# A change to a kernel

A Trainium2 kernel in raw Bass. Each change is traced through the code before it is run; then its result is given, and at the end why.

## The inputs

From the reference program:

~~~python
kernel_name = 'mk_recurrent_d1_jaxref_r8_9fa15f'
~~~

The reference program's inputs, by name, type and shape:

~~~text
L0_attn_x: float32 [8, 256, 128]
L0_attn_rms_w: float32 [128]
L0_attn_in_W: float32 [128, 512]
L0_attn_in_b: float32 [512]
L0_attn_conv_w: float32 [256, 4]
L0_attn_conv_b: float32 [256]
L0_attn_A_log: float32 [256, 16]
L0_attn_dbc_W: float32 [256, 48]
L0_attn_dbc_b: float32 [48]
L0_attn_dup_W: float32 [16, 256]
L0_attn_dup_b: float32 [256]
L0_attn_out_W: float32 [256, 128]
L0_attn_out_b: float32 [128]
L0_ffn_Wqkv: float32 [6, 128, 3072]
L0_ffn_q_scale: float32 [6, 64]
L0_ffn_k_scale: float32 [6, 64]
L0_ffn_Wo: float32 [6, 1024, 128]
L0_ffn_ln_g: float32 [6, 128]
L0_ffn_ln_b: float32 [6, 128]
L0_ffn_W1: float32 [6, 128, 682]
L0_ffn_b1: float32 [6, 682]
L0_ffn_W2: float32 [6, 341, 128]
L0_ffn_b2: float32 [6, 128]
~~~

## The kernel

This version passes the check below. Parts that the changes do not touch are left out, as marked.

~~~python
from contextlib import ExitStack
import numpy as np
import concourse.bass as bass
from concourse import mybir
ALU = mybir.AluOpType
ACT = mybir.ActivationFunctionType
AX_X = mybir.AxisListType.X
F32 = mybir.dt.float32
BF16 = mybir.dt.bfloat16
P = 128
LN_EXP = "natural_log_exp_and_others"
NB, SEQ, DM = 8, 256, 128
TILES = SEQ // P
DEPTH, HEADS, DH, WIN = 6, 16, 64, 32
INNER = HEADS * DH
GROUPS, GH = 4, 4
# ... lines 17 to 19 left out
DI, NST, KC, DTR = 256, 16, 4, 16
DBLK = DI // P
# ... lines 22 to 24 left out
MVEC = 10 + DBLK * KC
NVEC = 9
BSTEP = 6
LAST = STEPS - 1
LAST_B = STEPS - BSTEP
LAST_Z = 16 * (STEPS // BSTEP - 1)
NAB = 9
NREP = 4
NH = 9
ZSUM = 4
# ... lines 35 to 42 stand in the diff
X_ORDER = [("values_out", 3, 1, 1), ("scores", 0, 0, 1), ("scores", 1, 0, 1), ("values_out", 0, 0, 1),
           ("scores", 2, 0, 1), ("values_out", 1, 0, 1), ("scores", 3, 0, 1), ("values_out", 2, 0, 1)]
M_ORDER = [("z_x", 0, -2, 6), ("z_out", 0, 9, 6), ("z_dbc", 0, 1, 6), ("z_dup", 0, 1, 6), ("z_g", 0, 4, 6),
# ... lines 46 to 50 left out
    last, before = None, {}
# ... lines 52 to 59 left out
before = ("turn_p", 3, LAST - 1)
# ... lines 61 to 63 left out
    before = (kind, n, LAST)
# ... lines 65 to 69 left out
class Memory:
    def __init__(self, nc, ctx):
        self.nc, self.ctx = nc, ctx
    def sb(self, name, shape, dt=F32):
        return self.ctx.enter_context(self.nc.sbuf_tensor(name, shape, dt))
    def sem(self, name):
        return self.ctx.enter_context(self.nc.semaphore(name))
class Kept:
    def __init__(self, nc, ctx, t):
        m = Memory(nc, ctx)
        self.ident = m.sb("ident", [P, P])
        self.XT = m.sb("XT", [P, NB, SEQ + 1])
        self.ST = m.sb("ST", [P, NB, SEQ])
        self.HT = m.sb("HT", [P, NB, SEQ])
        self.wqkv = m.sb("wqkv", [P, 3 * INNER])
        self.wo = m.sb("wo", [P, 2 * GROUPS, DM])
        self.w1 = m.sb("w1", [P, 2, 2 * FFI])
        self.w2 = m.sb("w2", [P, 2, 3, DM])
        self.rot = m.sb("rot", [P, 2, TILES, 2, DH])
        self.vecs = m.sb("vecs", [P, DEPTH, NVEC])
        self.qks = m.sb("qks", [P, 2, 2, DH])
        self.stage = m.sb("stage", [P, SEQ])
        self.inW = m.sb("inW", [P, 2 * DI])
# ... lines 93 to 96 left out
        self.Aneg = m.sb("Aneg", [P, DBLK * NST])
        self.ysel = m.sb("ysel", [P, 2, WIN])
        mvec = m.sb("mvec", [P, MVEC])
        self.mvec = mvec
# ... lines 101 to 109 stand in the diff
        self.CONST_IN = 16 * len(self.consts)
def load_qkv(sp, t, k, l, piece):
    w = t["Wqkv"][l]
    c = piece * 512
    if piece < GROUPS:
        dst = k.wqkv[:, c:c + 512].rearrange("p (c n) -> p c n", c=2)
        src = w[:, 0:2 * INNER].rearrange("p (c g n) -> p c g n", c=2, g=GROUPS)[:, :, piece, :]
    else:
        dst, src = k.wqkv[:, c:c + 512], w[:, c:c + 512]
    sp.dma_start(dst, src).then_inc(k.wq_in[piece], 16)
def load_wo(sp, t, k, l):
    sp.dma_start(k.wo[:], t["Wo"][l].rearrange("(c p) n -> p c n", p=P)).then_inc(k.wo_in, 16)
def load_ff(sp, t, k, l):
    sp.dma_start(k.w1[:, l % 2], t["W1"][l]).then_inc(k.w1_in, 16)
    sp.dma_start(k.w2[:, l % 2, 0:2, :], t["W2"][l][0:2 * P, :].rearrange("(c p) n -> p c n", p=P)).then_inc(k.w2_in, 16)
    sp.dma_start(k.w2[0:FFI - 2 * P, l % 2, 2, :], t["W2"][l][2 * P:FFI, :]).then_inc(k.w2_in, 16)
def load_qks(sp, t, k, l):
    for n, name in enumerate(("q_scale", "k_scale")):
# ... lines 128 to 152 stand in the diff
        ]
        SMALL_IN = 16 * len(loads)
# ... lines 155 to 166 stand in the diff
            load_ff(sp, t, k, 0)
        @block.gpsimd
        def _(pool):
# ... lines 170 to 211 stand in the diff
            def link(ins):
# ... lines 213 to 245 stand in the diff
                link(dve.tensor_tensor(k.edge[:, :, 2 - n], k.edge[:, :, 3 - n], k.cvw[:, :, n], ALU.add))
            link(dve.tensor_tensor(k.cvbe[:], k.edge[:, :, 0], k.cvw[:, :, KC - 1], ALU.add))
            link(dve.tensor_tensor(k.cvbe[:], k.cvbe[:], k.inb[:, 0:DBLK], ALU.mult))
            link(dve.tensor_tensor(k.cvbe[:], k.cvbe[:], k.cvb, ALU.add))
# ... lines 250 to 255 stand in the diff
        R = (R2[:, 0], R2[:, 1])
# ... lines 257 to 267 stand in the diff
        XV = m.sb("XV", [P, 2, 2, TILES, P])
        AB = m.sb("AB", [P, NAB, 512])
        ssq = m.sb("ssq", [P, 64])
        ssc = m.sb("ssc", [P, 64])
        lnq = m.sb("lnq", [P, 64])
        yq = m.sb("yq", [P, 64])
# ... lines 274 to 281 stand in the diff
        Pb = m.sb("Pb", [P, 2, 8, 2 * WIN])
        PT = m.sb("PT", [P, 2, GH, P])
        OT = m.sb("OT", [P, 2 * GROUPS, 2, SEQ])
        xc = m.sb("xc", [P, 2, SEQ])
# ... lines 286 to 293 stand in the diff
        se = m.sb("se", [P, DBLK, SEQ])
        dbc = m.sb("dbc", [DTR + 2 * NST, SEQ])
        BC = m.sb("BC", [P, 2, 2, SEQ])
        du = m.sb("du", [P, 2, DBLK, SEQ])
# ... lines 298 to 307 stand in the diff
        g_full, a_full, w2_full = m.sem("g_full"), m.sem("a_full"), m.sem("w2_full")
        sq_done, qkT_done, exp_done = m.sem("sq_done"), m.sem("qkT_done"), m.sem("exp_done")
        PT_done, OT_done, v_copied = m.sem("PT_done"), m.sem("OT_done"), m.sem("v_copied")
        yq_done, sqx_done, yv_done, ge_done = m.sem("yq_done"), m.sem("sqx_done"), m.sem("yv_done"), m.sem("ge_done")
        mul_done, ss_done, ssc_done, rinv_done = m.sem("mul_done"), m.sem("ss_done"), m.sem("ssc_done"), m.sem("rinv_done")
        sub_done, den_done, ra_done, xc_done = m.sem("sub_done"), m.sem("den_done"), m.sem("ra_done"), m.sem("xc_done")
        xn_done, gate_done, rf_done = m.sem("xn_done"), m.sem("gate_done"), m.sem("rf_done")
        rs_done, nm_done, pn_done = m.sem("rs_done"), m.sem("nm_done"), m.sem("pn_done")
        dve_link, act_link = m.sem("dve_link"), m.sem("act_link")
        bc_in, tap_done, xs_done = m.sem("bc_in"), m.sem("tap_done"), m.sem("xs_done")
        rep_in = [m.sem(f"rep_in{n}") for n in range(NREP)]
        zx_full, zg_full, zd_full, zu_full = m.sem("zx_full"), m.sem("zg_full"), m.sem("zd_full"), m.sem("zu_full")
        zo_full, zy_full = m.sem("zo_full"), m.sem("zy_full")
        g_copied, dbc_copied, dx_copied = m.sem("g_copied"), m.sem("dbc_copied"), m.sem("dx_copied")
        ln_done, dA_done = m.sem("ln_done"), m.sem("dA_done")
        conv_done, scan_done, yg_done, st_done = m.sem("conv_done"), m.sem("scan_done"), m.sem("yg_done"), m.sem("st_done")
        x1_done, g_done, delta_done = m.sem("x1_done"), m.sem("g_done"), m.sem("delta_done")
# ... lines 325 to 337 stand in the diff
        def xpair(s):
            b = s % NB
            return XT[:, b:b + 2, 0:SEQ]
# ... lines 341 to 343 left out
        def m_free(eng, kind, n, s):
            before = M_BEFORE[kind, n, s]
            if before is not None:
                kind, n, s = before
                b = s // BSTEP
                sem, count = {"z_x": (conv_done, b + 1), "z_g": (g_copied, 2 * b + 2), "z_dbc": (dbc_copied, b + 1),
# ... lines 350 to 375 left out
        SB, OB = X[:, :, 0:SEQ], X[:, :, SEQ:2 * SEQ]
# ... lines 377 to 379 left out
        def _(sp):
            def spread(s, n):
                if not is_step(s):
                    return
                hf, tl = n // 2, n % 2
# ... lines 385 to 393 left out
            def arrange_x(s):
# ... lines 395 to 416 left out
            def other_weights(i):
                l = i // NB
                if i >= NB and i % NB == 0 and l < DEPTH:
                    sp.wait_ge(wo_full, 2 * NB * l)
                    sp.wait_ge(wo_in, 16 * l)
                    load_wo(sp, t, k, l)
                if i >= 0 and i % NB == 4 and l + 1 < DEPTH:
                    if l > 0:
                        sp.wait_ge(w2_full, NB // 2 * l)
# ... lines 426 to 432 stand in the diff
                sp.wait_ge(v_full, 4 * STEPS)
                sp.dma_start(wqkv[:, 0:NB * SEQ].rearrange("p (i n) -> p i n", n=DM),
                             t["x"].rearrange("b (i p) n -> p (b i) n", p=P)).then_inc(gx_in, 16)
            def store(p):
                sp.wait_ge(gadd_done, p + 1)
                sp.dma_start(t["out"].rearrange("b (i p) n -> p (b i) n", p=P)[:, 4 * p:4 * p + 4, :],
                             written(p).rearrange("p (i n) -> p i n", n=DM)).then_inc(stored, 16)
# ... lines 440 to 455 left out
            def replicate(s, n):
# ... lines 457 to 463 left out
                    sp.wait_ge(dA_done, chunks)
                    sp.wait_ge(bu_done, chunks)
                r = ROWS16[n]
# ... lines 467 to 472 stand in the diff
                next_qk(i, 2)
                spread(i, 0)
# ... lines 475 to 509 left out
        def _(pe):
# ... lines 511 to 549 left out
            def turn(s, u):
                if not is_step(s):
                    return
                t_free("turn", u, s)
                pe.wait_ge(nm_done, 8 * s + u + 1)
                for c in range(4):
                    mm = pe.transpose(T[:, c * P:(c + 1) * P], AB[:, (8 * s + u) % NAB, c * P:(c + 1) * P], ident[:])
                mm.then_inc(tr_full, 1)
# ... lines 558 to 676 left out
            def z_x(s):
                if not is_batch(s):
                    return
                m_free(pe, "z_x", 0, s)
                for c in range(DBLK):
                    mm = pe.matmul(M[:, c * SEQ:(c + 1) * SEQ], inW[:, c * P:(c + 1) * P], HT[:, s // BSTEP, :],
                                   start=True, stop=True)
                mm.then_inc(zx_full, 1)
# ... lines 685 to 692 left out
            def z_dbc(s):
# ... lines 694 to 697 left out
                for c in range(DBLK):
                    mm = pe.matmul(M[0:DTR + 2 * NST, 0:SEQ], dbcW[:, c, :], x1s[:, c, :], start=c == 0, stop=c == 1)
                mm.then_inc(zd_full, 1)
            def z_dup(s):
# ... lines 702 to 705 left out
                for c in range(DBLK):
                    mm = pe.matmul(M[:, c * SEQ:(c + 1) * SEQ], dupW[:, c * P:(c + 1) * P], dbc[0:DTR, :],
                                   start=True, stop=True)
                mm.then_inc(zu_full, 1)
            def z_sum(s, n):
# ... lines 711 to 719 left out
                for j in range(ZSUM * n, ZSUM * n + ZSUM):
                    _, rows, half = chunk(j)
                    strip, odd = rows // 2, rows % 2
                    mm = pe.matmul(Y[strip * WIN:(strip + 1) * WIN, :], ysel[:, odd, :],
# ... lines 724 to 726 left out
            def gate_turn(p):
# ... lines 728 to 734 left out
                for j in range(4):
                    mm = pe.transpose((C0, Y)[p % 2][:, j * P:(j + 1) * P], opened(p)[:, j // 2, j % 2 * P:(j % 2 + 1) * P], ident[:])
                mm.then_inc(gt_full, 1)
            def z_out(s):
# ... lines 739 to 741 left out
                m_free(pe, "z_out", 0, s)
                pe.wait_ge(yg_done, b + 1)
# ... lines 744 to 752 stand in the diff
                values_out(i - 1, 3)
                turn(i, 1)
                value(i, 3)
                scores(i, 0)
                turn(i, 2)
# ... lines 758 to 857 left out
        def _(act):
            links = [0]
            def link(ins):
                links[0] += 1
                ins.then_inc(act_link, 1)
                act.wait_ge(act_link, links[0])
            def square(s, u):
                if not is_step(s):
                    return
                n = 8 * s + u
                act.wait_ge(qk_full, n + 1)
                if n >= 2:
                    act.wait_ge(ss_done, n - 1)
                act.activation(sq[:, u % 2, :], R[u % 2][:], ACT.Square).then_inc(sq_done, 1)
            def copy_qk(s, u):
                if not is_step(s):
                    return
                g, tl = u // 2, u % 2
                act.wait_ge(tr_full, 8 * s + u + 1)
                if 4 * s + g >= 2:
                    act.wait_ge(s_full, 4 * s + g - 1)
                act.activation(qkT[:, g % 2, :, WIN + tl * P:WIN + (tl + 1) * P], T.rearrange("p (c t) -> p c t", c=4),
                               ACT.Copy).then_inc(qkT_done, 1)
            def expo(s, g):
                if not is_step(s):
                    return
                act.wait_ge(sub_done, 4 * s + g + 1)
                act.activation(Pb[:, g % 2], Pb[:, g % 2], ACT.Exp, scale=QK_SCALE / 4.0).then_inc(exp_done, 1)
            def copy_p(s, g):
                if not is_step(s):
                    return
                act.wait_ge(pt_full, 4 * s + g + 1)
                if 4 * s + g >= 2:
                    act.wait_ge(o_full, 4 * s + g - 1)
                act.activation(PT[:, g % 2], p_bank(s, g).rearrange("p (k j) -> p k j", j=P), ACT.Copy).then_inc(PT_done, 1)
            def copy_o(s, g):
                if not is_step(s):
                    return
                act.wait_ge(o_full, 4 * s + g + 1)
                if s >= 2:
                    act.wait_ge(wo_full, 4 * (s // 2 - 1) + g + 1)
                act.activation(OT[:, 2 * g:2 * g + 2, s % 2, :].rearrange("p c (t i) -> p t c i", t=TILES),
                               o_bank(s).rearrange("p t (c i) -> p t c i", c=2), ACT.Copy).then_inc(OT_done, 1)
            def copy_v(s, n):
                if not is_step(s):
                    return
                act.wait_ge(v_full, 4 * s + n + 1)
                hf, tl = n // 2, n % 2
                if s >= 1:
# ... lines 907 to 919 stand in the diff
                act.wait_ge(xc_done, s // 2 + 1)
                act.activation(sqx[:], centered(s), ACT.Square).then_inc(sqx_done, 1)
            def guess_v(s):
# ... lines 923 to 927 left out
                act.activation(yv2[:], yv[:], ACT.Square).then_inc(yv_done, 1)
# ... lines 929 to 952 left out
            def z_tap(s):
                if not is_batch(s):
                    return
                b = s // BSTEP
                act.wait_ge(zx_full, b + 1)
                if b > 0:
                    act.wait_ge(delta_done, b)
                for c in range(DBLK):
                    ins = act.activation(x1s[:, c, :], M[:, c * SEQ:(c + 1) * SEQ], ACT.Identity,
                                         scale=cvw[:, c, KC - 1:KC], bias=cvbe[:, c:c + 1])
                ins.then_inc(tap_done, 1)
# ... lines 964 to 1016 left out
            def z_decay(s, j):
# ... lines 1018 to 1020 left out
                r, rows, half = chunk(j)
# ... lines 1022 to 1025 left out
                    act.wait_ge(ra_done, STEPS)
                for c in range(DBLK):
                    col = 16 * c + 2 * rows + half
# ... lines 1029 to 1036 stand in the diff
                copy_qk(i, 1)
                z_decay(i - 6, 8)
                copy_v(i, 2)
# ... lines 1040 to 1145 left out
        def _(dve):
            links = [0]
            def link(ins):
                links[0] += 1
                ins.then_inc(dve_link, 1)
                dve.wait_ge(dve_link, links[0])
            def rotate(s, u):
# ... lines 1153 to 1160 stand in the diff
                for z, dst in ((0, qc), (1, qn)):
                    tab = rt[:, z, u % 2].rearrange("p c (o z d) -> p c o z d", o=1, z=2).broadcast_to([P, 2, GH, 2, DH // 2])
                    src = R[u % 2].rearrange("p (c h z d) -> p c h z d", c=2, h=GH, z=2)
                    out = dst[:, u % 2, :].rearrange("p (c h z d) -> p c h z d", c=2, h=GH, z=2)
                    ins = dve.tensor_tensor(out if z == 0 else out[:, :, :, ::-1, :], src, tab, ALU.mult)
                ins.then_inc(mul_done, 1)
            def sum_squares(s, u):
                if not is_step(s):
                    return
# ... lines 1170 to 1188 stand in the diff
                dve.wait_ge(s_full, 4 * s + g + 1)
                src = SB.rearrange("p o (h j) -> p o h j", h=4)
                link(dve.reduce_max(mx[:].rearrange("p (o h) -> p o h", o=2), src, AX_X))
                if 4 * s + g >= 2:
                    dve.wait_ge(pt_full, 4 * s + g - 1)
                dve.tensor_tensor(Pb[:, g % 2].rearrange("p (o h) j -> p o h j", o=2), src,
                                  mx[:].rearrange("p (o h e) -> p o h e", o=2, e=1).broadcast_to([P, 2, 4, 2 * WIN]),
                                  ALU.subtract).then_inc(sub_done, 1)
            def sum_p(s, g):
                if not is_step(s):
                    return
                dve.wait_ge(exp_done, 4 * s + g + 1)
                if 4 * s + g >= 2:
                    dve.wait_ge(pn_done, 4 * s + g - 1)
                link(dve.reduce_sum(den[:, g % 2, :], Pb[:, g % 2], AX_X))
                dve.reciprocal(rden[:, g % 2, :], den[:, g % 2, :]).then_inc(den_done, 1)
            def res_attention(s):
# ... lines 1206 to 1211 stand in the diff
                if not is_pair(s):
                    return
# ... lines 1214 to 1216 left out
                dve.tensor_tensor(centered(s), xpair(s), c_pair("mean", s), ALU.subtract).then_inc(xc_done, 1)
# ... lines 1218 to 1242 left out
            def z_conv(s):
# ... lines 1244 to 1247 left out
                for n in range(1, KC):
                    for c in range(DBLK):
                        ins = dve.scalar_tensor_tensor(x1s[:, c, n:], M[:, c * SEQ:(c + 1) * SEQ - n],
# ... lines 1251 to 1253 left out
            def z_scan(s, j):
# ... lines 1255 to 1259 left out
                for c in range(DBLK):
                    h = hb[:, n % NH, c, :]
                    ins = dve.tensor_tensor_scan(h, decay_bank(s, j)[:, c * SEQ:(c + 1) * SEQ], h, 0.0, ALU.mult, ALU.add)
# ... lines 1263 to 1271 left out
            def z_hc_last(j):
                _, _, half = chunk(j)
# ... lines 1274 to 1276 left out
            def gate_mul(p):
                dve.wait_ge(gsilu_done, 2 * p + 2)
                dve.wait_ge(st_done, 2 * p + 2)
                dve.tensor_tensor(opened(p), opened(p), ST[:, 2 * p:2 * p + 2, :], ALU.mult).then_inc(gmul_done, 1)
            def gate_add(p):
# ... lines 1282 to 1286 left out
                dve.tensor_tensor(written(p), (C0, Y)[p % 2][:], wqkv[:, p * 512:(p + 1) * 512], ALU.add).then_inc(gadd_done, 1)
            def z_state(s):
                if not is_batch(s):
                    return
# ... lines 1291 to 1299 stand in the diff
                softmax(i, 0)
                z_scan(i - 5, 5)
                z_scan(i - 8, 14)
# ... lines 1303 to 1394 left out
        def _(pool):
            links = [0]
            def link(ins):
                links[0] += 1
                ins.then_inc(pool_link, 1)
                pool.wait_ge(pool_link, links[0])
            def tables(l, tl):
                pool.wait_ge(qks_in, 32 * l + 32)
                for z in range(2):
                    pool.tensor_tensor(rt[:, z, tl], rot[:, z, tl], qks[:, l % 2], ALU.mult).then_inc(rt_done, 1)
            def rotate_sum(s, u):
                if not is_step(s):
                    return
                pool.wait_ge(mul_done, 8 * s + u + 1)
                n = 8 * s + u
                if n >= NAB:
                    pool.wait_ge(tr_full, n - NAB + 1)
                pool.tensor_tensor(AB[:, n % NAB, :], qc[:, u % 2, :], qn[:, u % 2, :], ALU.add).then_inc(rs_done, 1)
                if s % NB == NB - 1 and u >= 6 and s + 1 < STEPS:
                    tables(s // NB + 1, u - 6)
# ... lines 1415 to 1421 stand in the diff
                pool.tensor_tensor(o, o, r, ALU.mult).then_inc(nm_done, 1)
            def normalise_p(s, g):
                if not is_step(s):
                    return
                pool.wait_ge(den_done, 4 * s + g + 1)
                r = rden[:, g % 2, :].rearrange("p (h o) -> p h o", o=1).broadcast_to([P, 8, 2 * WIN])
                pool.tensor_tensor(Pb[:, g % 2], Pb[:, g % 2], r, ALU.mult).then_inc(pn_done, 1)
# ... lines 1429 to 1439 left out
            def z_bu(s, j):
# ... lines 1441 to 1444 left out
                r, _, half = chunk(j)
# ... lines 1446 to 1450 left out
                pool.tensor_tensor(hb[:, n % NH], rep[:, (8 * b + r) % NREP, 1],
                                   BC[:, 0, half:half + 1, :].broadcast_to([P, DBLK, SEQ]), ALU.mult).then_inc(bu_done, 1)
            def z_hc(s, j):
                if not is_batch(s):
                    return
                n = 16 * (s // BSTEP) + j
                _, _, half = chunk(j)
# ... lines 1458 to 1474 stand in the diff
                z_hc(i - 8, 12)
                normalise(i, 2)
                normalise(i, 3)
# ... lines 1478 to 1568 left out
    half = np.arange(0, DH, 2, dtype=f)
# ... lines 1570 to 1575 left out
    scale = np.power(base_scale[None, :], power[:, None]).astype(f)
    scale = np.concatenate([scale, scale], -1)
# ... lines 1578 to 1604 left out
    return np.concatenate([cols(g[n]) for n in ("in_b", "conv_b", "dup_b", "out_b", "rms_w", "conv_w")], 1)
# ... lines 1606 to 1641 left out
~~~

## The check

Each version is built for the chip and then run in the instruction-level simulator with its race detector on. The run must end, and the outputs must be finite and agree with the reference within bounds. A version can fail by a data race, a semaphore race, a deadlock, NaN or inf, wrong values, a read of memory that it has not written, or a refusal by the build. The simulator fills memory that was never written with NaN and refuses most reads of bytes that still belong to an earlier tile.

## Change 1, to the kernel above

~~~diff
--- before.py
+++ after.py
@@ -35,8 +35,9 @@
 ROWS16 = (0, 2, 4, 6, 1, 3, 5, 7)
 BC_IN = 8 * 16
 V_IN = 7 * 16
+FIRST = 1
 FIRST_TO_LAST = range(-2, STEPS + 9)
-STEADY = range(-2, LAST)
+STEADY = range(FIRST, LAST)
 T_ORDER = [("turn", 0, 0, 1), ("turn", 1, 0, 1), ("turn", 2, 0, 1), ("turn", 3, 0, 1), ("turn_p", 0, 0, 1),
            ("turn", 4, 0, 1), ("turn", 5, 0, 1), ("turn_p", 1, 0, 1), ("turn", 6, 0, 1), ("turn", 7, 0, 1),
            ("turn_p", 2, 0, 1), ("turn_p", 3, 0, 1)]
@@ -101,9 +102,17 @@
         self.inb, self.cvb, self.dupb = mvec[:, 0:4], mvec[:, 4:6], mvec[:, 6:8]
         self.outb, self.rmsw = mvec[:, 8:9], mvec[:, 9:10]
         self.cvw = mvec[:, 10:10 + DBLK * KC].rearrange("p (c k) -> p c k", k=KC)
+        self.identb = m.sb("identb", [P, P], BF16)
+        self.maskb = m.sb("maskb", [P, SEQ], BF16)
+        self.mean = m.sb("mean", [P, P])
+        self.rt = m.sb("rt", [P, 2, TILES, 2, DH])
+        self.qkT = m.sb("qkT", [P, 2, 4, WIN + SEQ])
+        self.V = m.sb("V", [P, 4, INNER])
+        self.ebias = m.sb("ebias", [P, 1])
+        self.eps = m.sb("eps", [P, 1])
         self.edge = m.sb("edge", [P, DBLK, KC - 1])
         self.cvbe = m.sb("cvbe", [P, DBLK])
-        self.const_in, self.qks_in = m.sem("const_in"), m.sem("qks_in")
+        self.const_in, self.qks_in, self.st_in = m.sem("const_in"), m.sem("qks_in"), m.sem("st_in")
         self.wq_in = [m.sem(f"wq_in{n}") for n in range(GROUPS + 2)]
         self.wo_in, self.w1_in, self.w2_in = m.sem("wo_in"), m.sem("w1_in"), m.sem("w2_in")
         self.consts = [(self.stage[:], t["c_mask"]), (self.rot[:], t["c_rot"]), (self.vecs[:], t["layer_vecs"])]
@@ -128,25 +137,29 @@
         sp.dma_start(k.qks[:, l % 2, n, :], t[name][l:l + 1, :].partition_broadcast(P)).then_inc(k.qks_in, 16)
 def start_phase(nc, t, k, banks):
     NI = NB * TILES
+    PIECES = 4
+    NP, NH2 = NI // PIECES, NI // 2
     with ExitStack() as ctx:
         m = Memory(nc, ctx)
         xin = m.sb("xin", [P, NI, DM])
         bst = m.sb("bst", [P, NI, 6])
         st2 = m.sb("st2", [P, NI, 2])
-        var = m.sb("var", [P, NI])
-        lnv = m.sb("lnv", [P, NI])
-        guess = m.sb("guess", [P, NI])
-        newt = m.sb("newt", [P, NI])
-        rstd = m.sb("rstd", [P, NI])
+        var = m.sb("var", [P, 2, NI])
+        lnv = m.sb("lnv", [P, 2, NI])
+        guess = m.sb("guess", [P, 2, NI])
+        newt = m.sb("newt", [P, 2, NI])
+        rstd = m.sb("rstd", [P, 2, NI])
         msq = m.sb("msq", [P, NI])
         XN = m.sb("XN", [P, NI, DM])
         HN = m.sb("HN", [P, NI, DM])
-        x_in, small_in, zeroed = m.sem("x_in"), m.sem("small_in"), m.sem("zeroed")
-        link_s, act_s = m.sem("s_link"), m.sem("s_act")
+        x_in = [m.sem(f"x_in{n}") for n in range(PIECES)]
+        ident_in, small_in, zeroed = m.sem("ident_in"), m.sem("small_in"), m.sem("zeroed")
+        link_s, act_s, made = m.sem("s_link"), m.sem("s_act"), m.sem("made")
         var_done, guess_done = m.sem("var_done"), m.sem("guess_done")
-        norm_done, tp_full, tp_copied = m.sem("norm_done"), m.sem("tp_full"), m.sem("tp_copied")
+        xn_norm, hn_norm, tp_full = m.sem("xn_norm"), m.sem("hn_norm"), m.sem("tp_full")
+        xt_copied, ht_copied = m.sem("xt_copied"), [m.sem("ht_act"), m.sem("ht_dve")]
         loads = [
-            (k.ident[:], t["c_ident"]), (k.mvec[:], t["mamba_vecs"]), (k.Aneg[:], t["A_rows"]), (k.inW[:], t["in_W"]),
+            (k.mvec[:], t["mamba_vecs"]), (k.Aneg[:], t["A_rows"]), (k.inW[:], t["in_W"]),
             (k.dbcW[:], t["dbc_W"].rearrange("(c p) n -> p c n", p=P)),
             (k.outW[:], t["out_W"].rearrange("(c p) n -> p c n", p=P)),
             (k.dupW[:], t["dup_W"]), (k.dbcb[:], t["dbc_b"]), (k.ysel[:], t["c_ysel"]),
@@ -155,12 +168,16 @@
         block = ctx.enter_context(nc.Block())
         @block.sync
         def _(sp):
-            sp.dma_start(xin[:], t["x"].rearrange("b (i p) n -> p (b i) n", p=P)).then_inc(x_in, 16)
-            for dst, src in loads:
-                sp.dma_start(dst, src).then_inc(small_in, 16)
+            x = t["x"].rearrange("b (i p) n -> p (b i) n", p=P)
+            for n in range(PIECES):
+                sp.dma_start(xin[:, n * NP:(n + 1) * NP, :], x[:, n * NP:(n + 1) * NP, :]).then_inc(x_in[n], 16)
+                if n == 0:
+                    sp.dma_start(k.ident[:], t["c_ident"]).then_inc(ident_in, 16)
             for dst, src in k.consts:
                 sp.dma_start(dst, src).then_inc(k.const_in, 16)
             load_qks(sp, t, k, 0)
+            for dst, src in loads:
+                sp.dma_start(dst, src).then_inc(small_in, 16)
             for piece in range(GROUPS + 2):
                 load_qkv(sp, t, k, 0, piece)
             load_wo(sp, t, k, 0)
@@ -170,42 +187,63 @@
             pool.memset(k.XT[DH:, :, 0:1], 0.0).then_inc(zeroed, 1)
             pool.wait_ge(zeroed, 1)
             pool.memset(k.XT[0:DH, :, SEQ:], 0.0).then_inc(zeroed, 1)
+            pool.memset(k.mean[:], 1.0 / DM).then_inc(made, 1)
+            pool.memset(k.ebias[:], 8.0 * float(np.log(2.0))).then_inc(made, 1)
+            pool.memset(k.eps[:], 1e-5).then_inc(made, 1)
+            for g in range(2):
+                pool.memset(k.qkT[:, g, :, 0:WIN], 0.0).then_inc(made, 1)
+            pool.wait_ge(made, 5)
+            pool.wait_ge(zeroed, 2)
+            pool.memset(k.V[0:WIN, 0, :], 0.0).then_inc(made, 1)
+            pool.wait_ge(made, 6)
+            pool.wait_ge(k.const_in, k.CONST_IN)
+            pool.wait_ge(k.qks_in, 32)
+            for tl in range(TILES):
+                for z in range(2):
+                    pool.tensor_tensor(k.rt[:, z, tl], k.rot[:, z, tl], k.qks[:, 0], ALU.mult).then_inc(made, 1)
+            pool.wait_ge(made, 6 + 2 * TILES)
         @block.tensor
         def _(pe):
-            pe.wait_ge(small_in, SMALL_IN)
+            pe.wait_ge(ident_in, 16)
             for n in range(8):
-                pe.wait_ge(norm_done, n // 4 + 1)
-                if n >= 2:
-                    pe.wait_ge(tp_copied, n - 1)
+                if n < 4:
+                    pe.wait_ge(xn_norm, n // 2 + 1)
+                else:
+                    pe.wait_ge(hn_norm, (n - 4) // 2 + 1)
+                    pe.wait_ge(xt_copied, n - 3)
                 src = XN if n < 4 else HN
                 for j in range(4):
-                    mm = pe.transpose(banks[n % 2][:, j * P:(j + 1) * P], src[:, 4 * (n % 4) + j, :], k.ident[:])
+                    mm = pe.transpose(banks[n % 4][:, j * P:(j + 1) * P], src[:, 4 * (n % 4) + j, :], k.ident[:])
                 mm.then_inc(tp_full, 1)
         @block.scalar
         def _(act):
             act.preload_act_table_set(LN_EXP)
-            for n in range(2):
-                act.wait_ge(var_done, n + 1)
-                act.activation(lnv[:], var[:], ACT.Ln).then_inc(guess_done, 1)
-                act.wait_ge(guess_done, 2 * n + 1)
-                act.activation(guess[:], lnv[:], ACT.Exp, scale=-0.5).then_inc(guess_done, 1)
+            for q in range(4):
+                z, h = q // 2, q % 2
+                half = slice(h * NH2, (h + 1) * NH2)
+                act.wait_ge(var_done, q + 1)
+                act.activation(lnv[:, z, half], var[:, z, half], ACT.Ln).then_inc(guess_done, 1)
+                act.wait_ge(guess_done, 2 * q + 1)
+                act.activation(guess[:, z, half], lnv[:, z, half], ACT.Exp, scale=-0.5).then_inc(guess_done, 1)
             act.wait_ge(zeroed, 2)
-            for n in range(8):
+            for n in range(4):
                 act.wait_ge(tp_full, n + 1)
-                src = banks[n % 2].rearrange("p (b t) -> p b t", t=SEQ)
-                i = n % 4
-                pair = slice(2 * i, 2 * i + 2)
-                if n < 4:
-                    act.activation(k.XT[0:DH, pair, 0:SEQ], src[0:DH], ACT.Copy)
-                    act.activation(k.XT[DH:, pair, 1:], src[DH:], ACT.Copy)
-                    act.activation(k.ST[:, pair, :], src, ACT.Copy).then_inc(tp_copied, 1)
-                else:
-                    act.activation(k.HT[:, pair, :], src, ACT.Identity, scale=k.rmsw).then_inc(tp_copied, 1)
+                src = banks[n].rearrange("p (b t) -> p b t", t=SEQ)
+                pair = slice(2 * n, 2 * n + 2)
+                act.activation(k.XT[0:DH, pair, 0:SEQ], src[0:DH], ACT.Copy)
+                act.activation(k.XT[DH:, pair, 1:], src[DH:], ACT.Copy).then_inc(xt_copied, 1)
+            act.wait_ge(k.const_in, k.CONST_IN)
+            act.activation(k.identb[:], k.ident[:], ACT.Copy).then_inc(act_s, 1)
+            act.activation(k.maskb[:], k.stage[:], ACT.Copy).then_inc(act_s, 1)
             act.wait_ge(small_in, SMALL_IN)
             act.activation(k.Aneg[:], k.Aneg[:], ACT.Exp).then_inc(act_s, 1)
-            act.wait_ge(act_s, 1)
+            act.wait_ge(act_s, 3)
             act.activation(k.Aneg[:], k.Aneg[:], ACT.Copy, scale=-1.0).then_inc(act_s, 1)
-            act.wait_ge(act_s, 2)
+            for i in (0, 2):
+                act.wait_ge(tp_full, 5 + i)
+                src = banks[i].rearrange("p (b t) -> p b t", t=SEQ)
+                act.activation(k.HT[:, 2 * i:2 * i + 2, :], src, ACT.Identity, scale=k.rmsw).then_inc(ht_copied[0], 1)
+            act.wait_ge(ht_copied[0], 2)
         @block.vector
         def _(dve):
             count = [0]
@@ -213,33 +251,57 @@
                 count[0] += 1
                 ins.then_inc(link_s, 1)
                 dve.wait_ge(link_s, count[0])
-            def row(ap):
-                return ap.rearrange("p (i o) -> p i o", o=1).broadcast_to([P, NI, DM])
-            def rsqrt(n):
-                dve.wait_ge(guess_done, 2 * n + 2)
-                link(dve.tensor_tensor(newt[:], guess[:], guess[:], ALU.mult))
-                link(dve.scalar_tensor_tensor(newt[:], newt[:], -0.5, var[:], ALU.mult, ALU.mult))
-                link(dve.scalar_tensor_tensor(rstd[:], newt[:], 1.5, guess[:], ALU.add, ALU.mult))
-            dve.wait_ge(x_in, 16)
-            for i in range(NI):
-                ins = dve.bn_stats(bst[:, i, :], xin[:, i, :])
-            link(ins)
-            for i in range(NI):
-                ins = dve.bn_aggr(st2[:, i, :], bst[:, i, :])
-            link(ins)
-            dve.tensor_scalar(var[:], st2[:, :, 1], 1e-5, None, ALU.add).then_inc(var_done, 1)
-            link(dve.tensor_copy(msq[:], st2[:, :, 0]))
-            link(dve.tensor_tensor(XN[:], xin[:], row(msq[:]), ALU.subtract))
+            def half(h):
+                return slice(h * NH2, (h + 1) * NH2)
+            def stats(n):
+                dve.wait_ge(x_in[n], 16)
+                for i in range(n * NP, (n + 1) * NP):
+                    ins = dve.bn_stats(bst[:, i, :], xin[:, i, :])
+                return ins
+            def gather(h):
+                for i in range(h * NH2, (h + 1) * NH2):
+                    ins = dve.bn_aggr(st2[:, i, :], bst[:, i, :])
+                link(ins)
+                dve.tensor_scalar(var[:, 0, half(h)], st2[:, half(h), 1], 1e-5, None, ALU.add).then_inc(var_done, 1)
+            def rsqrt(z, h):
+                v, g = var[:, z, half(h)], guess[:, z, half(h)]
+                w, r = newt[:, z, half(h)], rstd[:, z, half(h)]
+                dve.wait_ge(guess_done, 4 * z + 2 * h + 2)
+                link(dve.tensor_tensor(w, g, g, ALU.mult))
+                link(dve.scalar_tensor_tensor(w, w, -0.5, v, ALU.mult, ALU.mult))
+                link(dve.scalar_tensor_tensor(r, w, 1.5, g, ALU.add, ALU.mult))
+            def norm_rows(h):
+                for i in range(h * NH2, (h + 1) * NH2):
+                    ins = dve.tensor_scalar(XN[:, i, :], xin[:, i, :], st2[:, i, 0:1], rstd[:, 0, i:i + 1], ALU.subtract, ALU.mult)
+                ins.then_inc(xn_norm, 1)
+            def mean_square(h):
+                r, q = rstd[:, 0, half(h)], msq[:, half(h)]
+                link(dve.tensor_tensor(q, r, r, ALU.mult))
+                link(dve.tensor_tensor(q, q, st2[:, half(h), 1], ALU.mult))
+                dve.tensor_scalar(var[:, 1, half(h)], q, 1e-6, None, ALU.add).then_inc(var_done, 1)
+            def rms_rows(h):
+                dve.wait_ge(xn_norm, h + 1)
+                r = rstd[:, 1, half(h)].rearrange("p (i o) -> p i o", o=1).broadcast_to([P, NH2, DM])
+                dve.tensor_tensor(HN[:, half(h), :], XN[:, half(h), :], r, ALU.mult).then_inc(hn_norm, 1)
+            stats(0)
+            link(stats(1))
+            gather(0)
+            stats(2)
+            link(stats(3))
+            gather(1)
             dve.wait_ge(var_done, 1)
-            rsqrt(0)
-            dve.tensor_tensor(XN[:], XN[:], row(rstd[:]), ALU.mult).then_inc(norm_done, 1)
-            dve.wait_ge(norm_done, 1)
-            link(dve.tensor_tensor(HN[:], XN[:], XN[:], ALU.mult))
-            link(dve.reduce_sum(msq[:], HN[:], AX_X))
-            dve.tensor_scalar(var[:], msq[:], 1.0 / DM, 1e-6, ALU.mult, ALU.add).then_inc(var_done, 1)
+            rsqrt(0, 0)
+            norm_rows(0)
             dve.wait_ge(var_done, 2)
-            rsqrt(1)
-            dve.tensor_tensor(HN[:], XN[:], row(rstd[:]), ALU.mult).then_inc(norm_done, 1)
+            rsqrt(0, 1)
+            norm_rows(1)
+            mean_square(0)
+            mean_square(1)
+            dve.wait_ge(var_done, 4)
+            rsqrt(1, 0)
+            rms_rows(0)
+            rsqrt(1, 1)
+            rms_rows(1)
             dve.wait_ge(small_in, SMALL_IN)
             link(dve.tensor_copy(k.edge[:, :, 2], k.cvw[:, :, 0]))
             for n in (1, 2):
@@ -250,6 +312,11 @@
             for c in range(DBLK):
                 ins = dve.tensor_scalar(k.edge[:, c, :], k.edge[:, c, :], k.inb[:, c:c + 1], -1.0, ALU.mult, ALU.mult)
             link(ins)
+            for i in (1, 3):
+                dve.wait_ge(tp_full, 5 + i)
+                src = banks[i].rearrange("p (b t) -> p b t", t=SEQ)
+                dve.tensor_scalar(k.HT[:, 2 * i:2 * i + 2, :], src, k.rmsw, None, ALU.mult).then_inc(ht_copied[1], 1)
+            dve.wait_ge(ht_copied[1], 2)
 def main_phase(nc, t, k, R2, T, C0, X, M, Y):
     with ExitStack() as ctx:
         m = Memory(nc, ctx)
@@ -257,11 +324,8 @@
         ident, XT, ST, HT, wqkv = k.ident, k.XT, k.ST, k.HT, k.wqkv
         inW, dbcW, outW, dupW, dbcb, Aneg, ysel = k.inW, k.dbcW, k.outW, k.dupW, k.dbcb, k.Aneg, k.ysel
         inb, dupb, outb, cvw, cvbe, edge = k.inb, k.dupb, k.outb, k.cvw, k.cvbe, k.edge
-        rot, vecs, qks, wo, w1, w2, stage = k.rot, k.vecs, k.qks, k.wo, k.w1, k.w2, k.stage
-        identb = m.sb("identb", [P, P], BF16)
-        maskb = m.sb("maskb", [P, SEQ], BF16)
-        mean = m.sb("mean", [P, P])
-        rt = m.sb("rt", [P, 2, TILES, 2, DH])
+        rot, vecs, qks, wo, w1, w2 = k.rot, k.vecs, k.qks, k.wo, k.w1, k.w2
+        identb, maskb, mean, rt, qkT, V, ebias, eps = k.identb, k.maskb, k.mean, k.rt, k.qkT, k.V, k.ebias, k.eps
         sq = m.sb("sq", [P, 2, 512])
         qc = m.sb("qc", [P, 2, 512])
         qn = m.sb("qn", [P, 2, 512])
@@ -274,8 +338,6 @@
         yq2 = m.sb("yq2", [P, 64])
         tq = m.sb("tq", [P, 64])
         rinv = m.sb("rinv", [P, 64])
-        qkT = m.sb("qkT", [P, 2, 4, WIN + SEQ])
-        V = m.sb("V", [P, 4, INNER])
         mx = m.sb("mx", [P, 8])
         den = m.sb("p_den", [P, 2, 8])
         rden = m.sb("p_rden", [P, 2, 8])
@@ -286,8 +348,6 @@
         sqx = m.sb("sqx", [P, 2, SEQ])
         yv = m.sb("yv", [P, 2, SEQ])
         ge = m.sb("ge", [P, 3, 512])
-        ebias = m.sb("ebias", [P, 1])
-        eps = m.sb("eps", [P, 1])
         yv2 = sqx
         x1s = m.sb("x1s", [P, DBLK, SEQ])
         gs = m.sb("gs", [P, DBLK, SEQ])
@@ -298,10 +358,10 @@
         delta, u = du[:, 0], du[:, 1]
         rep = m.sb("rep", [P, NREP, 2, DBLK, SEQ])
         hb = m.sb("hb", [P, NH, DBLK, SEQ])
-        const_in, wq_in, wo_in, w1_in, w2_in, qks_in = k.const_in, k.wq_in, k.wo_in, k.w1_in, k.w2_in, k.qks_in
+        wq_in, wo_in, w1_in, w2_in, qks_in, st_in = k.wq_in, k.wo_in, k.w1_in, k.w2_in, k.qks_in, k.st_in
         xv_in = [m.sem("xv_in0"), m.sem("xv_in1")]
         v_in = [m.sem("v_in0"), m.sem("v_in1")]
-        pool_set, mask_set, rt_done = m.sem("pool_set"), m.sem("mask_set"), m.sem("rt_done")
+        rt_done = m.sem("rt_done")
         qk_full, v_full, tr_full, s_full = m.sem("qk_full"), m.sem("v_full"), m.sem("tr_full"), m.sem("s_full")
         pt_full, o_full = m.sem("pt_full"), m.sem("o_full")
         wo_full, mean_full, var_full = m.sem("wo_full"), m.sem("mean_full"), m.sem("var_full")
@@ -325,13 +385,16 @@
         bu_done, hc_done, pool_link = m.sem("bu_done"), m.sem("hc_done"), m.sem("pool_link")
         gx_in, gsilu_done, gmul_done = m.sem("gx_in"), m.sem("gsilu_done"), m.sem("gmul_done")
         gt_full, gadd_done, stored, hc_last = m.sem("gt_full"), m.sem("gadd_done"), m.sem("stored"), m.sem("hc_last")
-        POOL_SET = 6
         def is_step(s):
             return 0 <= s < STEPS
         def is_pair(s):
             return 0 <= s < STEPS and s % 2 == 0
         def is_batch(s):
             return 0 <= s < STEPS and s % BSTEP == 0
+        def part(s, h):
+            return slice(32 * h, 32 * h + 32) if s == 0 else slice(0, 64)
+        def parts(s, h):
+            return h + 1 if s == 0 else s + 2
         def chunk(j):
             n = 4 * (j // 8) + j % 4
             return n, ROWS16[n], (j // 4) % 2
@@ -426,7 +489,8 @@
                         sp.wait_ge(w1_in, 16 * l + 16)
                         sp.wait_ge(w2_in, 32 * l + 32)
                         sp.wait_ge(qks_in, 32 * l + 32)
-                        sp.wait_ge(rt_done, 4 * l)
+                        if l > 1:
+                            sp.wait_ge(rt_done, 4 * (l - 1))
                     load_ff(sp, t, k, l + 1)
                     load_qks(sp, t, k, l + 1)
             def reload_x():
@@ -467,6 +531,14 @@
                 sp.dma_start(rep[:, (8 * b + n) % NREP].rearrange("p z c t -> p (z c t)"),
                              du[r::8].rearrange("d (o z) c t -> d o (z c t)", o=1).broadcast_to([16, 8, 2 * DBLK * SEQ]))\
                   .then_inc(rep_in[(8 * b + n) % NREP], 16)
+            def take_state():
+                for h in range(2):
+                    q = slice(h * DH, (h + 1) * DH)
+                    sp.dma_start(ST[q, :, :], XT[q, :, h:h + SEQ]).then_inc(st_in, 16)
+            arrange_x(0)
+            take_state()
+            for n in range(4):
+                spread(0, n)
             for i in STEADY:
                 replicate(i - 6, 6)
                 next_qk(i, 1)
@@ -744,9 +816,48 @@
                 for c in range(DBLK):
                     mm = pe.matmul(M[:, 0:SEQ], outW[:, c, :], gs[:, c, :], start=c == 0, stop=c == 1)
                 mm.then_inc(zo_full, 1)
-            pe.wait_ge(const_in, k.CONST_IN)
-            pe.wait_ge(pool_set, POOL_SET)
-            pe.wait_ge(mask_set, 2)
+            qk(0, 0)
+            qk(0, 1)
+            z_x(0)
+            qk(0, 2)
+            qk(0, 3)
+            qk(0, 4)
+            qk(0, 5)
+            qk(0, 6)
+            turn(0, 0)
+            qk(0, 7)
+            turn(0, 1)
+            value(0, 0)
+            scores(0, 0)
+            value(0, 1)
+            turn(0, 2)
+            value(0, 2)
+            turn(0, 3)
+            value(0, 3)
+            scores(0, 1)
+            qk(1, 0)
+            qk(1, 1)
+            turn_p(0, 0)
+            qk(1, 2)
+            turn(0, 4)
+            qk(1, 3)
+            values_out(0, 0)
+            turn(0, 5)
+            qk(1, 4)
+            scores(0, 2)
+            turn_p(0, 1)
+            qk(1, 5)
+            qk(1, 6)
+            turn(0, 6)
+            values_out(0, 1)
+            turn(0, 7)
+            qk(1, 7)
+            scores(0, 3)
+            turn_p(0, 2)
+            value(1, 0)
+            values_out(0, 2)
+            turn_p(0, 3)
+            value(1, 1)
             for i in STEADY:
                 value(i, 2)
                 turn(i, 0)
@@ -907,13 +1018,14 @@
                     act.wait_ge(o_full, 4 * (s - 1) + 2 * hf + 2)
                 act.activation(V[:, 1 + 2 * tl, hf * 512:hf * 512 + 512], R[n % 2][:], ACT.Copy)\
                    .then_inc(v_copied, 1)
-            def guess_q(s):
-                if not is_step(s):
-                    return
-                act.wait_ge(ssc_done, s + 1)
-                link(act.activation(lnq[:], ssc[:], ACT.Ln, scale=2.0 ** 16))
-                link(act.activation(yq[:], lnq[:], ACT.Exp, scale=-0.5, bias=ebias[:]))
-                act.activation(yq2[:], yq[:], ACT.Square).then_inc(yq_done, 1)
+            def guess_q(s, h=0):
+                if not is_step(s):
+                    return
+                q = part(s, h)
+                act.wait_ge(ssc_done, parts(s, h))
+                link(act.activation(lnq[:, q], ssc[:, q], ACT.Ln, scale=2.0 ** 16))
+                link(act.activation(yq[:, q], lnq[:, q], ACT.Exp, scale=-0.5, bias=ebias[:]))
+                act.activation(yq2[:, q], yq[:, q], ACT.Square).then_inc(yq_done, 1)
             def square_x(s):
                 if not is_pair(s):
                     return
@@ -1029,8 +1141,52 @@
                     ins = act.activation(decay_bank(s, j)[:, c * SEQ:(c + 1) * SEQ], rep[:, (8 * (s // BSTEP) + r) % NREP, 0, c, :], ACT.Exp,
                                          scale=Aneg[:, col:col + 1])
                 ins.then_inc(dA_done, 1)
-            act.wait_ge(const_in, k.CONST_IN)
-            act.wait_ge(pool_set, POOL_SET)
+            square(0, 0)
+            square(0, 1)
+            z_tap(0)
+            square(0, 2)
+            square(0, 3)
+            square(0, 4)
+            guess_q(0, 0)
+            square(0, 5)
+            square(0, 6)
+            copy_qk(0, 0)
+            square(0, 7)
+            copy_qk(0, 1)
+            copy_v(0, 0)
+            guess_q(0, 1)
+            copy_v(0, 1)
+            copy_qk(0, 2)
+            expo(0, 0)
+            copy_v(0, 2)
+            copy_qk(0, 3)
+            copy_v(0, 3)
+            square(1, 0)
+            expo(0, 1)
+            square(1, 1)
+            copy_p(0, 0)
+            square(1, 2)
+            copy_qk(0, 4)
+            square(1, 3)
+            copy_qk(0, 5)
+            copy_o(0, 0)
+            square(1, 4)
+            z_silu(0)
+            copy_p(0, 1)
+            expo(0, 2)
+            square(1, 5)
+            square(1, 6)
+            copy_qk(0, 6)
+            copy_o(0, 1)
+            copy_qk(0, 7)
+            square(1, 7)
+            copy_p(0, 2)
+            expo(0, 3)
+            copy_v(1, 0)
+            guess_q(1)
+            copy_p(0, 3)
+            copy_o(0, 2)
+            copy_v(1, 1)
             for i in STEADY:
                 copy_qk(i, 0)
                 copy_o(i - 1, 3)
@@ -1153,8 +1309,8 @@
                 if not is_step(s):
                     return
                 n = 8 * s + u
-                if s % NB == 0 and u < TILES:
-                    dve.wait_ge(rt_done, 2 * TILES * (s // NB) + 2 * (u + 1))
+                if s >= NB and s % NB == 0 and u < TILES:
+                    dve.wait_ge(rt_done, 2 * TILES * (s // NB - 1) + 2 * (u + 1))
                 dve.wait_ge(sq_done, n + 1)
                 if n >= 2:
                     dve.wait_ge(rs_done, n - 1)
@@ -1170,19 +1326,21 @@
                 dve.wait_ge(sq_done, 8 * s + u + 1)
                 dve.reduce_sum(ssq[:, 8 * u:8 * u + 8], sq[:, u % 2, :].rearrange("p (h d) -> p h d", d=DH), AX_X)\
                    .then_inc(ss_done, 1)
-            def guard_q(s):
-                if not is_step(s):
-                    return
-                dve.wait_ge(ss_done, 8 * s + 8)
-                dve.tensor_scalar(ssc[:], ssq[:], 1e-24, None, ALU.max).then_inc(ssc_done, 1)
-            def norm_q(s):
-                if not is_step(s):
-                    return
-                dve.wait_ge(yq_done, s + 1)
-                link(dve.tensor_tensor(tq[:], ssc[:], yq2[:], ALU.mult))
+            def guard_q(s, h=0):
+                if not is_step(s):
+                    return
+                q = part(s, h)
+                dve.wait_ge(ss_done, 4 * h + 4 if s == 0 else 8 * s + 8)
+                dve.tensor_scalar(ssc[:, q], ssq[:, q], 1e-24, None, ALU.max).then_inc(ssc_done, 1)
+            def norm_q(s, h=0):
+                if not is_step(s):
+                    return
+                q = part(s, h)
+                dve.wait_ge(yq_done, parts(s, h))
+                link(dve.tensor_tensor(tq[:, q], ssc[:, q], yq2[:, q], ALU.mult))
                 if s > 0:
                     dve.wait_ge(nm_done, 8 * s)
-                dve.scalar_tensor_tensor(rinv[:], tq[:], 3.0, yq[:], ALU.subtract, ALU.mult).then_inc(rinv_done, 1)
+                dve.scalar_tensor_tensor(rinv[:, q], tq[:, q], 3.0, yq[:, q], ALU.subtract, ALU.mult).then_inc(rinv_done, 1)
             def softmax(s, g):
                 if not is_step(s):
                     return
@@ -1206,6 +1364,8 @@
                 if not is_pair(s):
                     return
                 dve.wait_ge(wo_full, 2 * s + 4)
+                if s == 0:
+                    dve.wait_ge(st_in, 32)
                 for h in range(2):
                     dve.tensor_tensor(xhalf(s, h), c_pair("w_out", s)[h * DH:(h + 1) * DH], xhalf(s, h), ALU.add).then_inc(ra_done, 1)
             def center(s):
@@ -1291,9 +1451,53 @@
                 b = s // BSTEP
                 dve.wait_ge(zo_full, b + 1)
                 dve.scalar_tensor_tensor(ST[:, b, :], M[:, 0:SEQ], outb, ST[:, b, :], ALU.add, ALU.add).then_inc(st_done, 1)
-            dve.wait_ge(const_in, k.CONST_IN)
-            dve.tensor_copy(maskb[:], stage[:]).then_inc(mask_set, 1)
-            dve.tensor_copy(identb[:], ident[:]).then_inc(mask_set, 1)
+            rotate(0, 0)
+            sum_squares(0, 0)
+            rotate(0, 1)
+            sum_squares(0, 1)
+            rotate(0, 2)
+            sum_squares(0, 2)
+            rotate(0, 3)
+            sum_squares(0, 3)
+            guard_q(0, 0)
+            rotate(0, 4)
+            norm_q(0, 0)
+            sum_squares(0, 4)
+            rotate(0, 5)
+            sum_squares(0, 5)
+            rotate(0, 6)
+            sum_squares(0, 6)
+            rotate(0, 7)
+            sum_squares(0, 7)
+            guard_q(0, 1)
+            softmax(0, 0)
+            norm_q(0, 1)
+            sum_p(0, 0)
+            z_conv(0)
+            rotate(1, 0)
+            sum_squares(1, 0)
+            softmax(0, 1)
+            rotate(1, 1)
+            sum_squares(1, 1)
+            sum_p(0, 1)
+            rotate(1, 2)
+            sum_squares(1, 2)
+            rotate(1, 3)
+            sum_squares(1, 3)
+            softmax(0, 2)
+            rotate(1, 4)
+            sum_squares(1, 4)
+            sum_p(0, 2)
+            rotate(1, 5)
+            sum_squares(1, 5)
+            rotate(1, 6)
+            sum_squares(1, 6)
+            softmax(0, 3)
+            sum_squares(1, 7)
+            guard_q(1)
+            sum_p(0, 3)
+            rotate(1, 7)
+            norm_q(1)
             for i in STEADY:
                 z_gate(i - 9)
                 res_ff(i - 4)
@@ -1415,7 +1619,7 @@
             def normalise(s, u):
                 if not is_step(s):
                     return
-                pool.wait_ge(rinv_done, s + 1)
+                pool.wait_ge(rinv_done, parts(s, u // 4))
                 pool.wait_ge(rs_done, 8 * s + u + 1)
                 o = AB[:, (8 * s + u) % NAB, :].rearrange("p (h d) -> p h d", d=DH)
                 r = rinv[:, 8 * u:8 * u + 8].rearrange("p (h o) -> p h o", o=1).broadcast_to([P, 8, DH])
@@ -1458,17 +1662,33 @@
                 pool.wait_ge(scan_done, n + 1)
                 h = hb[:, n % NH]
                 pool.tensor_tensor(h, h, BC[:, 1, half:half + 1, :].broadcast_to([P, DBLK, SEQ]), ALU.mult).then_inc(hc_done, 1)
-            pool.memset(mean[:], 1.0 / DM).then_inc(pool_set, 1)
-            pool.memset(ebias[:], 8.0 * float(np.log(2.0))).then_inc(pool_set, 1)
-            pool.memset(eps[:], 1e-5).then_inc(pool_set, 1)
-            for g in range(2):
-                pool.memset(qkT[:, g, :, 0:WIN], 0.0).then_inc(pool_set, 1)
-            pool.wait_ge(pool_set, POOL_SET - 1)
-            pool.memset(V[0:WIN, 0, :], 0.0).then_inc(pool_set, 1)
-            pool.wait_ge(pool_set, POOL_SET)
-            pool.wait_ge(const_in, k.CONST_IN)
-            for tl in range(TILES):
-                tables(0, tl)
+            rotate_sum(0, 0)
+            rotate_sum(0, 1)
+            rotate_sum(0, 2)
+            rotate_sum(0, 3)
+            rotate_sum(0, 4)
+            normalise(0, 0)
+            normalise(0, 1)
+            rotate_sum(0, 5)
+            rotate_sum(0, 6)
+            normalise(0, 2)
+            normalise(0, 3)
+            rotate_sum(0, 7)
+            normalise(0, 4)
+            normalise(0, 5)
+            normalise_p(0, 0)
+            rotate_sum(1, 0)
+            normalise(0, 6)
+            normalise(0, 7)
+            rotate_sum(1, 1)
+            normalise_p(0, 1)
+            rotate_sum(1, 2)
+            rotate_sum(1, 3)
+            rotate_sum(1, 4)
+            normalise_p(0, 2)
+            rotate_sum(1, 5)
+            rotate_sum(1, 6)
+            normalise_p(0, 3)
             for i in STEADY:
                 normalise(i, 0)
                 normalise(i, 1)
~~~

### Trace

1. The diff, hunk by hunk.
- Constants: `FIRST = 1`; `STEADY` now starts at 1 instead of -2.
- `Kept`: `identb, maskb, mean, rt, qkT, V, ebias, eps` move in from `main_phase`; new semaphore `st_in`.
- `start_phase` buffers and semaphores: `var, lnv, guess, newt, rstd` gain a dimension of 2; `x_in` becomes four semaphores; `ident` leaves `loads` for `ident_in`.
- Start SP: x in four pieces, loads reordered. Start Pool: the memsets and layer 0's `rt`, on `made`.
- Start PE: four banks, `xn_norm/hn_norm/xt_copied`. Start ACT: quarters, no `ST` copy, `identb`, `maskb`, half of `HT`. Start DVE: halves, plus the other half of `HT`.
- Main: the names above come from `k`; `pool_set`, `mask_set` go; `part`/`parts` are added.
- Main SP: `rt_done` wait shifted; `take_state` writes `ST` by DMA.
- Each engine: a written-out prologue replaces trips -2, -1 and 0.
- `guess_q, guard_q, norm_q, normalise` split step 0 in halves; `rotate` shifts `rt_done`; `res_attention(0)` waits `st_in`.

2. Start statistics. NI=16, NP=4, NH2=8. `stats(0)`, `link(stats(1))` cover rows 0..7 after `x_in[0]`, `x_in[1]`. `gather(0)` links the aggregates and then raises `var_done` to 1; `gather(1)` raises it to 2. ACT at q takes `guess_done` to 2q+1, waits for it, then reaches 2q+2. `rsqrt` waits 4z+2h+2: 2, 4, 6, 8 for q=0..3. The DVE's own re-read of `var` is behind `var_done` 1, 2 and 4. Every dependent pair inside `rsqrt` and `mean_square` goes through `link`, which matters because the Trainium skill's VectorE page says the drain does not make a same-engine read-after-write safe. Values: the mean square of a centred, scaled row is var·rstd², which is what `mean_square` forms.

3. Start transposes. n=0,1 wait `xn_norm` 1 and read rows 0..7; n=2,3 wait 2. n=4..7 wait `hn_norm` 1,1,2,2 and `xt_copied` 1..4, so bank n%4 is overwritten only after ACT emptied it. ACT takes n=4 and 6 at `tp_full` 5 and 7 from banks 0 and 2; DVE takes n=5 and 7 at 6 and 8 from banks 1 and 3. No two engines meet in one bank. Whether the caller passes four banks is in left-out lines.

4. Does ACT read `k.ident` without waiting `ident_in`? ACT has passed `tp_full` 4, raised by PE transposes that follow `pe.wait_ge(ident_in, 16)`. Ordered transitively. `stage` has its own wait: `act.wait_ge(k.const_in, k.CONST_IN)`. `k.rmsw` lies in `mvec`, still in `loads`; ACT and DVE both pass `SMALL_IN` before their `HT` copies. In `Aneg`, the Exp is the third `act_s` increment, and `act.wait_ge(act_s, 3)` stands before the Copy. The last ACT wait, `ht_copied[0]` 2, comes from instructions ahead of it on a strict FIFO.

5. Pool set-up. `made`: mean, ebias, eps and two `qkT` give 5, `V` 6, then four `rt` products give 10 = 6 + 2·TILES. `rot` is covered by `const_in`, `qks` by `qks_in` 32. Operands are SBUF only, legal for Pool. The moved buffers were already live in the main phase beside `Kept`, so its peak does not grow.

6. `rt_done` now starts with `tables(1, ·)`. `rotate(8,0)` waits 4·0+2=2 and `rotate(8,1)` 4: right. SP for layer l+1 overwrites the slot of l-1. Tables 1..l-1 are 4(l-1); for l=1 the user was the start phase, done. Right.

7. `ST`. The removed copy placed all 128 transposed rows. `take_state` uses `XT[0:64, :, 0:256]` and `XT[64:128, :, 1:257]`, the exact slices ACT wrote. Can `XT` change under the DMA? The printed writer is `res_attention`, and at s=0 it waits `st_in` 32, both DMAs in full. Later DVE writers and the `ST` readers `z_state` and `gate_mul` stand behind that wait on the same engine. Closed.

8. Step 0 split. `ssc_done`, `yq_done`, `rinv_done` reach 1 and 2 for step 0, then s+2 for step s; `parts` gives h+1, then s+2. `guard_q(0,0)` waits `ss_done` 4 and reads columns 0:32, written by u=0..3. `normalise(0,u)` waits 1 for u<4, else 2. Does `guess_q(1)` overwrite `yq` under `norm_q(0,1)`? It waits `ssc_done` 3, from `guard_q(1)`, which is behind `norm_q(0,1)` on DVE. Closed. `norm_q(1)` waits `nm_done` 8, and Pool's prologue issues all eight.

9. Is the prologue order that of the bank tables? T in the prologue: turn 0,1,2,3, turn_p 0, turn 4,5, turn_p 1, turn 6,7, turn_p 2,3, exactly `T_ORDER`. X: scores 0, 1, values_out 0, scores 2, values_out 1, scores 3, values_out 2, as `X_ORDER`; `values_out(0,3)` follows in trip 1. R: qk 0..7, value 0..3, qk(1, 0..7), value(1, 0..1); trip 1 begins with `value(i, 2)`.

10. Deadlock, first part. `square(0,4)` needs `ss_done` 3; DVE gets there with `rotate(0,2)` held only by `rs_done` 1. `guess_q(0,0)` needs `guard_q(0,0)`, which needs square 3. `norm_q(0,0)` needs that guess, standing before square 5. Pool's `normalise(0,0)` follows `rotate_sum(0,4)`, `mul_done` 5, available from `rotate(0,4)` before `norm_q`. PE `turn(0,0)` follows qk(0,6); ACT `copy_qk(0,0)` follows square 6. `qk(0,7)` needs multiply 5, whose `rs_done` is 4. No cycle.

11. Deadlock, middle and end. `guess_q(0,1)` needs square 7 only, ahead of it. `softmax(0,0)` needs scores(0,0), with `copy_qk(0,1)` ahead on ACT. `turn_p(0,0)` needs `sum_p(0,0)`, then `normalise_p(0,0)`; Pool before it needs `rinv_done` 2, from `norm_q(0,1)`, just ahead on DVE. `rotate_sum(1,1)` is n=9 and needs `tr_full` 1. `rotate(1,6)` needs `rs_done` 13 from `rotate_sum(1,4)`, which needs `tr_full` 4. `copy_v(1,0)` needs `o_full` 2, from values_out(0,1). `value(1,1)` lets R[1] go after `rotate(1,7)`, whose `rs_done` is 14 from `rotate_sum(1,5)`. `guess_q(1)` needs `ss_done` 16, from sum_squares(1,7) after square(1,7). `copy_p(0,3)` needs `pn_done` 4 after `rotate_sum(1,6)`, `tr_full` 6. All earlier in their queues.

12. Are calls dropped between prologue and trip 1? `rotate_sum(1,7)` must be in trip 1 of Pool's left-out body. `arrange_x` appears for 0 only; `value(1, 0)` needs step 1's data, which fits `XV`'s [2, 2, TILES, P] holding a pair per slot, but its body and the loop's offset are left out. `z_silu(0)` likewise. This stays open, with no printed line against it.

13. Weighing. No printed line gives a fault. The riskiest new access is the DMA of `ST` from `XT`, closed by `dve.wait_ge(st_in, 32)`; the remaining risk is an unseen loop offset or bank list, which would show as a hang or a refusal. The forecast is a pass.

Verdict before the run: it passes the check (chance of passing: 82 in 100).

### Result

The version passed the check. It also gave the right result on a Trainium2 chip.

## Why change 1 passed

A near version deadlocked:

~~~text
DeadlockException: Deadlock detected!
simulate(): machine quiescent with 41 timeline(s) still parked — deadlock:
  Core 0: PE waits for SP, SP waits for ACT, ACT waits for PE.
  Core 0: PE is stuck at I-1974 (Matmult, kernel.py:682): v_in0 (Sem132) is 0 and must be >= 112. SP I-34
~~~

From that version to this one:

~~~diff
--- before.py
+++ after.py
@@ -538,4 +538,6 @@
             arrange_x(0)
             take_state()
+            for n in range(4):
+                spread(0, n)
             for i in STEADY:
                 replicate(i - 6, 6)
~~~

The new `STEADY = range(FIRST, LAST)` with `FIRST = 1` drops trips -2, -1 and 0 on every engine, so each of their calls that acts on a real step must reappear in that engine's prologue. On SP trip 0 held `spread(i, 0)`. The passing version restores it as `for n in range(4): spread(0, n)`, after `take_state()` and before the loop.

The near version differs only by lacking those two lines. Its message shows a PE Matmult needing `v_in0` at 112 while the semaphore is 0. Since `V_IN = 7 * 16` is 112, none of step 0's increments had arrived. The waits of `spread` and the body of `values_out` are left out, so the rest is likely: PE stops at `values_out(0, 0)`, ACT then waits for `tr_full` in `copy_qk(0, 5)`, and SP, already in trip 1, waits for an ACT copy of step 1 that stands later in ACT's queue. This matches the message's cycle PE, SP, ACT.

With the loop present, likely each `spread(0, n)` follows an ACT `copy_v(0, n)`. All four of those stand before `copy_qk(0, 5)` in ACT's prologue, so SP can finish step 0 before PE needs it.

The deciding rule, that every waited increment needs an issued producer not queued behind the waiter, comes from the code and the message. The version also gave the right result on a chip.

The trace in hindsight. The decisive dependency, `spread(0, n)` feeding `v_in0`, was never traced: step 1 omits the call, step 11 uses `values_out(0,1)` without it, and step 12 lists `arrange_x` but not `spread`.

Step 10, "held only by `rs_done` 1", is false: `rotate(0,2)` also waits `sq_done` 3, met by `square(0,2)`. Step 11, "needs square 7 only", is false: `guess_q(0,1)` waits `ssc_done` 2 from `guard_q(0,1)`, which needs `ss_done` 8 and stands behind `norm_q(0,0)`. Neither changes the absence of a cycle.

Steps 3, 10, 11 and 12 rest partly on left-out bodies: the four banks, the `qk` and `value` waits, `rotate_sum(1,7)` and the `arrange_x` offset. The result settles these doubts for this version.

To carry over. When a loop's first trips are replaced by a hand-written prologue, list every call of the dropped trips on every queue, DMA issuers included, and match each consumer's semaphore count to a producer that is still issued ahead of it.
